# A change to a kernel

A Trainium2 kernel in raw Bass. Each change is traced through the code before it is run; then its result is given, and at the end why.

## The inputs

From the reference program:

~~~python
kernel_name = 'mk_gnn_preln_d4_gnn_r8_113cc4'
~~~

The reference program's inputs, by name, type and shape:

~~~text
x: float32 [12500, 64]
src: int32 [400000]
dst: int32 [400000]
edge_weight: float32 [400000]
L0_gnn_W1: float32 [128, 64]
L0_gnn_b1: float32 [64]
L0_gnn_W2: float32 [64, 64]
L0_gnn_b2: float32 [64]
L1_gnn_W: float32 [64, 64]
L1_gnn_b: float32 [64]
L2_gnn_W1: float32 [128, 64]
L2_gnn_b1: float32 [64]
L2_gnn_W2: float32 [128, 64]
L2_gnn_b2: float32 [64]
L3_gnn_W_self: float32 [64, 64]
L3_gnn_b_self: float32 [64]
L3_gnn_W_neigh: float32 [64, 64]
L3_gnn_b_neigh: float32 [64]
~~~

## The kernel

This version passes the check below. Parts that the changes do not touch are left out, as marked.

~~~python
import concourse.bass as bass
from concourse import mybir
from contextlib import ExitStack
N, E, D = 12500, 400000, 64
P = 128
TILES = -(-N // P)
ROWS = P * TILES
LANE = E // P
K = 25
R = 5
BLOCKS = LANE // K
VL = 5
JJ = K // VL
VLEN = LANE // VL
ROUND = 1.5 * 2.0 ** 23
ITERS = BLOCKS // R
HG = 5
HBUF = 5
CH = 128
NCHUNK = E // CH
VS = 16
VB = P // VS
CW = VB * 4
GB = 4
DG = 31
RH = TILES // 2
SLICES = [(h, a, 9 if a == 40 else 8) for h in range(2) for a in range(0, 48, 8)]
BYTE_BUFS, WIDE_BUFS = 4, 3
WIDENS = "ADADAADADAAD"
HIST = [range(0, VS), range(VS, K)]
SKIP = 20000.0
AHEAD = 3
CHUNK = 25
PIVOTS = LANE // CHUNK
NT = 7
NGROUPS = TILES // NT
SG = 512
GMAX = 880
UG = 4
UNITS = GMAX // UG
RW = 98
CLEAR_COLS, CLEAR_ROWS, CLEAR_FIRST = 280, 10, 8
MSG_OF = (0, 1, 2, 0, 1)
SUB_ROWS = SG // P
FULL = 3.4028234663852886e38
LAST_ROWS = N - (P - 1) * TILES
BEYOND = 2.0 * E
def build(nc, x, src, dst, edge_weight, l0_w1, l0_b1, l0_w2, l0_b2, l1_w, l1_b,
          l2_w1, l2_b1, l2_w2, l2_b2, l3_ws, l3_bs, l3_wn, l3_bn, out):
    f32, bf16, i32, u8 = mybir.dt.float32, mybir.dt.bfloat16, mybir.dt.int32, mybir.dt.uint8
    ALU, ACT, AX = mybir.AluOpType, mybir.ActivationFunctionType, mybir.AxisListType
    assert E % CH == 0 and ROWS + NCHUNK + 1 <= GB * DG * P <= BLOCKS * P and DG % 2 == 1
    assert K == JJ * VL and VLEN == BLOCKS * JJ and VL * E + LANE < 2 ** 24
    assert N <= ROWS and E == P * LANE and LANE == K * R * ITERS and BLOCKS == R * ITERS
    assert (E + TILES * (SG - 1)) // SG <= GMAX and UNITS % 4 == 0 and GMAX * SG * RW == P * ((BLOCKS - R) * CLEAR_ROWS + (R - 1) * CLEAR_FIRST) * CLEAR_COLS
    ctx = ExitStack()
    with ctx:
        def sb(name, shape, dt=f32):
            return ctx.enter_context(nc.sbuf_tensor(name, shape, dt))
        def ps(name, shape):
            return ctx.enter_context(nc.psum_tensor(name, shape, f32))
        sems = {}
        def sem(name):
            if name not in sems:
                sems[name] = ctx.enter_context(nc.semaphore(name))
            return sems[name]
        def dram(name, shape, dt=f32):
            return nc.dram_tensor(name, shape, dt).ap()
        tab_edge_a = dram("tab_edge_a", (ROWS, D))
        tab_edge_b = dram("tab_edge_b", (ROWS, D))
        x_pad = dram("x_pad", (ROWS, D))
        counts = [dram(f"counts{h}", (BLOCKS, P, RH, P), u8) for h in range(2)]
        agg = dram("agg", (ROWS, D))
        k_lin, r_lin = dram("k_lin", (E,)), dram("r_lin", (E,))
        kr = dram("kr", (NCHUNK + P, 2 * CH))
        rel_lin, node_lin = dram("rel_lin", (P * P,), bf16), dram("node_lin", (P * P,))
        keep_lin, mark_lin = dram("keep_lin", (P * P,)), dram("mark_lin", (P * P,))
        chunk_lin = dram("chunk_lin", (P, P), i32)
        tab_last = dram("tab_last", (ROWS, D))
        edge_rows = dram("edge_rows", (E, D))
        first_rows = dram("first_rows", (E, D))
        q_lin = dram("q_lin", (E,))
        records_flat = dram("records", (GMAX * SG * RW,))
        records = records_flat.rearrange("(n f) -> n f", f=RW)
        sums = dram("sums", (P * (GMAX + 1), D))
        by_lane = sums.rearrange("(p g) f -> p g f", p=P)
        e_src, e_dst = dram("e_src", (E, 1), i32), dram("e_dst", (E, 1), i32)
        e_weight = dram("e_weight", (E, 1))
        places = dram("places", (ROWS + P, 1))
        X = sb("X", [P, TILES, D])
        HM = sb("HM", [P, 2, TILES, D])
        H, M = HM[:, 0, :, :], HM[:, 1, :, :]
        dst_f = sb("dst_f", [P, LANE])
        keep = sb("keep", [P, LANE])
        RF = sb("RF", [P, 2 * R * K * D])
        half = R * K * D
        ring = RF[:, 0:half].rearrange("p (r k f) -> p r k f", r=R, k=K)
        fill = RF[:, half:2 * half].rearrange("p (r k f) -> p r k f", r=R, k=K)
        idx = sb("idx", [P, R, K], i32)
        idx2 = sb("idx2", [P, R, K], i32)
        rblk, qblk = sb("rblk", [P, R, K]), sb("qblk", [P, R, K])
        wblk = sb("wblk", [P, R, K])
        mblk = sb("mblk", [P, 2, K])
        rtwice = sb("rtwice", [P, K, 2], bf16)
        inrank, atbase = sb("inrank", [P, K]), sb("atbase", [P, K])
        ident_b = sb("ident_b", [P, P], bf16)
        laneg_i = sb("laneg_i", [P, 1], i32)
        endg_i = sb("endg_i", [P, TILES], i32)
        laneg = sb("laneg", [P, 1])
        dupjunk = sb("dupjunk", [P, 2, 4, P], bf16)
        hT = sb("hT", [P, 2, 512])
        eqw = sb("eqw", [P, 2, 4, P])
        pivots = sb("pivots", [P, 5 * PIVOTS])
        hq, hr, ht, pivot, hi_f = (pivots[:, k * PIVOTS:(k + 1) * PIVOTS] for k in range(5))
        hi = hi_f.bitcast(i32)
# ... lines 116 to 119 left out
        before = sb("before", [P, P])
# ... lines 121 to 265 left out
        def wait(e, name, n):
            if not (isinstance(n, int) and n <= 0):
                e.wait_ge(sem(name), n)
        def gate(e):
            e.sem_inc(sem("gate_" + e.engine.name), 1)
# ... lines 271 to 436 left out
            def column(c):
                wait(e, "g_settled", c)
                gate(e)
                ch(e.tensor_copy(c_dst[:, :], raw_dst[:, bass.ds(c, 1)]))
                ch(e.tensor_copy(c_src[:, :], raw_src[:, bass.ds(c, 1)]))
                ch(e.tensor_copy(c_w[:, :], raw_w[:, bass.ds(c, 1)]))
                ch(e.tensor_copy(c_dst_f[:, :], c_dst[:, :]))
                e.sem_inc(sem("g_column"), 1)
                wait(e, "g_spread", c + 1)
                gate(e)
                ch(e.scalar_tensor_tensor(out=match[:, 0, :], in0=pa[:, :], scalar=c_dst_f[:, 0:1],
                                          in1=earlier[:, :], op0=ALU.is_equal, op1=ALU.mult,
                                          accum_out=c_rank[:, :]))
                ch(e.scalar_tensor_tensor(out=match[:, 1, :], in0=pa[:, :], scalar=c_dst_f[:, 0:1],
                                          in1=before[:, :], op0=ALU.is_equal, op1=ALU.mult,
                                          accum_out=c_after[:, :]))
                ch(e.tensor_scalar(c_after[:, :], c_after[:, :], 0.0, None, ALU.is_gt))
                ch(e.tensor_tensor(c_step[:, :], spare[:, :], c_dst_f[:, :], ALU.subtract))
                ch(e.tensor_tensor(c_step[:, :], c_step[:, :], c_after[:, :], ALU.mult))
                ch(e.tensor_tensor(c_home[:, :], c_step[:, :], c_dst_f[:, :], ALU.add))
                wait(e, "g_next", c * 16 + 16)
                gate(e)
                ch(e.tensor_tensor(c_pos[:, :], c_next[:, :], c_rank[:, :], ALU.add))
                ch(e.scalar_tensor_tensor(out=c_new[:, :], in0=c_next[:, :], scalar=1.0, in1=c_rank[:, :],
                                          op0=ALU.add, op1=ALU.add))
                ch.clear()
                e.sem_inc(sem("g_placed"), 1)
            each_column(e, column)
            e.wait_ge(sem("g_moved"), 96)
            lane_tables(e, ch)
            ch.clear()
        def sort_tensor(e):
            count_tensor(e, "hg", 0, SGRP, True)
            with e.Fori(1, SITERS) as i:
                count_tensor(e, "hg", i * SGRP, SGRP, False)
            e.wait_ge(sem("g_counted"), 1)
            e.matmul(pa[:, 0:1], before[:, :], col["tot"][:, :], start=True, stop=True)\
                .then_inc(sem("g_offset"), 1)
            def column(c):
                wait(e, "g_column", c + 1)
                gate(e)
                e.matmul(pa[:, :], c_dst_f[:, 0:1].broadcast_to([P, P]), ident[:, :], start=True, stop=True)\
                    .then_inc(sem("g_spread"), 1)
            each_column(e, column)
        def sort_gpsimd(e):
            e.dma_start(raw_src, lanes(src)).then_inc(sem("g_moved"), 16)
            e.dma_start(raw_w, lanes(edge_weight)).then_inc(sem("g_moved"), 16)
            e.wait_ge(sem("g_table"), 1)
            e.dma_start(places[0:ROWS, :].rearrange("(p t) o -> p (t o)", p=P), stat["tmp"][:, :])\
                .then_inc(sem("g_moved"), 16)
            e.dma_start(places[ROWS:ROWS + P, :], zero_row[:, 0:1]).then_inc(sem("g_moved"), 16)
            e.wait_ge(sem("g_moved"), 64)
            def column(c):
                wait(e, "g_column", c + 1)
                gate(e)
                e.indirect_dma_start(out=c_next[:, :], out_offset=None, in_=places[:, :],
                                     in_offset=bass.IndirectOffsetOnAxis(ap=c_dst[:, 0:1], axis=0))\
                    .then_inc(sem("g_next"), 16)
                wait(e, "g_placed", c + 1)
                gate(e)
                for table, where, value in ((e_dst, c_pos, c_dst), (e_src, c_pos, c_src),
                                            (e_weight, c_pos, c_w), (places, c_home, c_new)):
                    e.indirect_dma_start(out=table[:, :],
                                         out_offset=bass.IndirectOffsetOnAxis(ap=where[:, 0:1], axis=0),
                                         in_=value[:, :], in_offset=None).then_inc(sem("g_put"), 16)
                e.wait_ge(sem("g_put"), 64)
                e.sem_clear(sem("g_put"))
                e.sem_inc(sem("g_settled"), 1)
            each_column(e, column)
            e.dma_start(raw_dst, dst_l).then_inc(sem("g_moved"), 16)
            e.dma_start(prev_i[1:P, :], dst_l[0:P - 1, LANE - 1:LANE], allow_slow_non_contiguous=True)\
                .then_inc(sem("g_moved"), 16)
            e.wait_ge(sem("g_moved"), 96)
        def lane_tables(e, ch):
            ch(e.tensor_copy(first_i[:, :], raw_dst[:, 0:LANE:VLEN]))
            ch(e.tensor_copy(dst_f[:, :], raw_dst))
            ch(e.tensor_copy(col["first"][:, :], first_i[:, 0:1]))
            ch(e.tensor_copy(col["prev"][:, :], prev_i[:, :]))
        def gather_slot(e, i, r, table):
            b = i * R + r
            if isinstance(i, int):
                e.wait_ge(sem("first_indices"), 16 * R)
            else:
                wait(e, f"indexed{r}", i * 16)
            gate(e)
            for j in range(K):
                if j in (3, 5, 8, 10, 13, 15, 18, 20, 23) and not (isinstance(b, int) and b < 3):
                    wait(e, "batched", b * (VB + 2) + (j * 2 // 5 - 3 * (VB + 2)))
                    gate(e)
                e.indirect_dma_start(out=ring[:, r, j, :], out_offset=None, in_=table[:, :],
                                     in_offset=bass.IndirectOffsetOnAxis(ap=idx[:, r, own(j):own(j) + 1], axis=0))\
                    .then_inc(sem(f"moved{r}"), 16)
        def own(j):
            return j % VL * JJ + j // VL
        def index_load(e, i, r):
            e.dma_start(by_part(idx[:, r, :]), by_part(src_l)[:, :, bass.ds((i * R + r) * JJ, JJ)])\
                .then_inc(sem("first_indices" if isinstance(i, int) else f"indexed{r}"), 16)
        def key_load(e, i, r):
            b = i * R + r
            first = e.value_load(chunk0[0:1, bass.ds(b, 1)], min_val=0, max_val=NCHUNK)
            e.dma_start(crow[:, r, :], kr[bass.ds(first, P), :]).then_inc(sem(f"first{r}"), 16)
            e.dma_start(rel[:, r, :], brow(rel_lin[bass.ds(b * P, P)])).then_inc(sem(f"first{r}"), 16)
            e.dma_start(less[0:1, r, :], node_lin[bass.ds(b * P, P)].rearrange("(a n) -> a n", a=1))\
                .then_inc(sem(f"first{r}"), 16)
        def pass_index(e, i, r):
            wait(e, f"moved{r}", i * (16 * K))
            gate(e)
            wait(e, "scanned", i * R + (r - R + 2))
            gate(e)
            wait(e, f"stored{r}", i * 16)
            gate(e)
            index_load(e, i, r)
            key_load(e, i, r)
        def pass_store(e, b, i, r):
            wait(e, "scanned", b + 1)
            e.dma_start(lrows(edge_rows)[:, bass.ds(b * K, K), :], ring[:, r, :, :])\
                .then_inc(sem(f"stored{r}"), 16)
        def pair_onehots(e, to, values, m):
            n = values.shape[1]
            return e.tensor_tensor(to[:, 0:n // 2, :, :],
                                   number[:, 0:m, :].unsqueeze(1).broadcast_to([P, n // 2, m, 2]),
                                   values.rearrange("p (g k) -> p g k", k=2).unsqueeze(2).broadcast_to([P, n // 2, m, 2]),
                                   ALU.is_equal)
        def row_onehots(e, to, twice, m):
            n = twice.shape[1]
            return e.tensor_tensor(to[:, 0:n, :].rearrange("p k (q h) -> p k q h", h=2),
                                   iota_b[:, 0:m].rearrange("p (q h) -> p q h", h=2).unsqueeze(1)
                                   .broadcast_to([P, n, m // 2, 2]),
                                   twice.unsqueeze(2).broadcast_to([P, n, m // 2, 2]), ALU.is_equal)
        def load_masks(e, chain, i, r):
            chain(e.tensor_copy(mblk[:, 0, :].rearrange("p (c v) -> p c v", v=VL), masks_in((i * R + r) * JJ)))
        def masks_in(c):
            return keep[:, :].rearrange("p (v c) -> p c v", v=VL)[:, bass.ds(c, JJ), :]
        def columns(buf, r, c):
            return buf[:, r, c * VL:(c + 1) * VL, :]
        def earlier_columns(buf, r, c):
            return columns(buf, r, c - 1) if c else columns(buf, (r - 1) % R, JJ - 1)
        def groups(e, body):
            for g in range(3):
                body(g, g % 2)
            with e.Fori(2, DG // 2 + 1) as j:
                body(j * 2 - 1, 1)
                body(j * 2, 0)
        def widened(n, s):
            who = WIDENS[s]
            return "widened_" + who, n * WIDENS.count(who) + (WIDENS[:s].count(who) + 1)
        def widen(e, n, s):
            nr = SLICES[s][2]
            wait(e, f"slice_in{s % BYTE_BUFS}", n * (16 * len(SLICES) // BYTE_BUFS) + (s // BYTE_BUFS * 16 + 16))
            wait(e, "slice_used", n * len(SLICES) + (s - WIDE_BUFS + 1))
            gate(e)
            to, of = wide[s % WIDE_BUFS][:, 0:GB * nr * P], narrow[s % BYTE_BUFS][:, 0:GB * nr * P]
            if WIDENS[s] == "A":
                e.activation(to, of, ACT.Copy).then_inc(sem("widened_A"), 1)
            else:
                e.tensor_copy(to, of).then_inc(sem("widened_D"), 1)
        def dense_sync(e, l):
            wait(e, "planed", l * NGROUPS + 1)
            def group(g, u):
                n = g + l * DG
                wait(e, "rows_scanned", n - 1)
                gate(e)
                e.dma_start(scan_k[u], brow(keep_lin[bass.ds(g * (GB * P), GB * P)])).then_inc(sem(f"keep_in{u}"), 16)
                for s, (h, a, nr) in enumerate(SLICES):
                    if isinstance(g, int) and g == 0 and s == BYTE_BUFS - 1:
                        wait(e, "planed", (l + 1) * NGROUPS)
                    m = n - 1 if s < BYTE_BUFS else n
                    wait(e, *widened(m, (s - BYTE_BUFS) % len(SLICES)))
                    gate(e)
                    e.dma_start(narrow[s % BYTE_BUFS][:, 0:GB * nr * P].rearrange("p (b c) -> p b c", b=GB),
                                counts[h][bass.ds(g * GB, GB), :, a:a + nr, :].rearrange("b q r k -> q b (r k)"))\
                        .then_inc(sem(f"slice_in{s % BYTE_BUFS}"), 16)
            groups(e, group)
            for u in range(2):
                e.wait_ge(sem(f"scattered{u}"), 16 * GB * (DG // 2 + 1 - u) * (l + 1))
            e.dma_start(M, nrows(agg)).then_inc(sem("agg_in"), 16)
        def dense_tensor(e, l):
            def turn_rows(n, u):
                wait(e, "rows_scanned", n + 1)
                wait(e, "rows_out", n)
                gate(e)
                for k in range(GB):
                    last = e.matmul(bk[1][:, k * D:(k + 1) * D], scan_t[u][:, k * P:(k + 1) * P], two_eye[:, :],
                                    start=True, stop=True)
                last.then_inc(sem("rows_turned"), 1)
            def high_mid(u, t, part):
                for k in range(2):
                    last = e.matmul(tp[u][k * D:(k + 1) * D, :], hi_mid[:, t, k * D:(k + 1) * D], part,
                                    start=t == 0, stop=t == TILES - 1, skip_group_check=True)
                return last
            def rest_of(u, t, part):
                k = t % 2
                return e.matmul(om[u][k * D:(k + 1) * D, :], low[:, t, :], part,
                                start=t < 2, stop=t >= TILES - 2, skip_group_check=True)
            def group(g, u):
# ... lines 632 to 739 left out
        def fix_gpsimd(e):
            for r in range(R):
                e.wait_ge(sem(f"stored{r}"), 16 * ITERS)
# ... lines 743 to 805 left out
        def wait_messages_moved(e, i, r):
            if r < 2:
                wait(e, f"moved{r + 3}", i * (16 * K) + 16 * ITERS * K)
            elif r == 2:
                wait(e, "moved2", i * (16 * K) + 16 * ITERS * K)
            else:
                wait(e, f"moved{r - 3}", i * (16 * K) + (16 * ITERS * K + 16 * K))
# ... lines 813 to 825 left out
        def _(e):
# ... lines 827 to 852 left out
            for r in range(R):
                index_load(e, 0, r)
# ... lines 855 to 918 left out
            for r in range(R):
                e.wait_ge(sem(f"moved{r}"), 16 * ITERS * (2 * K))
# ... lines 921 to 943 left out
        def _(e):
# ... lines 945 to 989 left out
            def body4(i):
                for r in range(R):
                    wait(e, "targets", i * R + (r + 1))
                    gate(e)
                    for j in range(K):
                        e.indirect_dma_start(out=records[:, :],
                                             out_offset=bass.IndirectOffsetOnAxis(ap=idx2[:, r, j:j + 1], axis=0),
                                             in_=msgs[MSG_OF[r]][:, j, :], in_offset=None).then_inc(sem(f"moved{r}"), 16)
# ... lines 998 to 1006 left out
        def _(e):
# ... lines 1008 to 1252 left out
            def open_slot(b, r, i):
                settle(fill_chain)
                e.sem_inc(sem("filled0"), 1)
                wait(e, f"moved{r}", i * (16 * K) + 16 * K)
# ... lines 1257 to 1277 left out
            def slot0(b, r, i, nb, nr, ni):
# ... lines 1279 to 1297 left out
                e.sem_inc(sem("scanned"), 1)
# ... lines 1299 to 1434 left out
            def body4(i):
                for r in range(R):
# ... lines 1437 to 1461 left out
                    wait(e, f"moved{r}", i * (16 * K) + 16 * ITERS * K)
# ... lines 1463 to 1789 left out
~~~

## The check

Each version is built for the chip and then run in the instruction-level simulator with its race detector on. The run must end, and the outputs must be finite and agree with the reference within bounds. A version can fail by a data race, a semaphore race, a deadlock, NaN or inf, wrong values, a read of memory that it has not written, or a refusal by the build. The simulator fills memory that was never written with NaN and refuses most reads of bytes that still belong to an earlier tile. The race detector takes semaphore waits and drains, with what follows from them, as order. Queue order serves between TensorE's matmuls and transposes, except in the row-tile case below; on another engine it does not order a compute instruction's write after an earlier compute instruction's read, whatever the distance. It also counts as data races, when nothing orders them, two engines on one PSUM bank and 32-partition quadrant, reads included; two matmuls from different row tiles of one tiling mode into one bank and quadrant; and two Pool instructions in which different Q7 cores both read or both write the same 16 partitions, the cores being counted from each operand's start partition. A wait on an engine's compute instruction covers its earlier compute instructions. Most reads of SBUF or PSUM bytes last written under another tensor's name are refused, padding included.

## Change 1, to the kernel above

~~~diff
--- before.py
+++ after.py
@@ -30,6 +30,7 @@
 HIST = [range(0, VS), range(VS, K)]
 SKIP = 20000.0
 AHEAD = 3
+DEEP = 3
 CHUNK = 25
 PIVOTS = LANE // CHUNK
 NT = 7
@@ -523,6 +524,9 @@
                 if j in (3, 5, 8, 10, 13, 15, 18, 20, 23) and not (isinstance(b, int) and b < 3):
                     wait(e, "batched", b * (VB + 2) + (j * 2 // 5 - 3 * (VB + 2)))
                     gate(e)
+                if j >= DEEP:
+                    wait(e, f"moved{r}", i * (16 * K) + 16 * (j - DEEP + 1))
+                    gate(e)
                 e.indirect_dma_start(out=ring[:, r, j, :], out_offset=None, in_=table[:, :],
                                      in_offset=bass.IndirectOffsetOnAxis(ap=idx[:, r, own(j):own(j) + 1], axis=0))\
                     .then_inc(sem(f"moved{r}"), 16)
~~~

### Trace

1. Hunk 1 adds the Python constant `DEEP = 3` and touches no buffer. Hunk 2 sits in `gather_slot`. For `j >= DEEP` it adds, on the issuing queue, a wait on `moved{r}` for `i*(16*K) + 16*(j - DEEP + 1)` and a `gate(e)`. The wait comes before the indirect DMA that writes `ring[:, r, j, :]` and increments `moved{r}` by 16. No tile, bank, shape or index changes.

2. Names and operands. `DEEP` is a module integer, defined before use. `moved{r}` already exists through `sem()`. The wait value is an affine expression in `i`, the same form as the `batched` wait and as `moved{r}` in `pass_index`. `gate(e)` adds one to `gate_gpsimd`, whose use is otherwise not printed. Nothing new is read from memory, so no unwritten bytes are involved.

3. Can the wait be unreachable? With K = 25, a gather slot contributes 400 to `moved{r}`. First trip, `i = 0`, `r = 0`: gathers j = 0, 1, 2 are issued without the new wait and raise `moved0` to at most 48. At j = 3 the wait is for 16. At j = 4 it is for 32, with 64 issued. At j = 24 it is for 16*22 = 352, with 384 issued. The target is always two DMAs below what is already issued.

4. Middle and last trips. At `i = 10`, slot r has 4000 from ten earlier gathers, and at j = 3 the wait is for 4016 with 4048 issued. LANE = 3125, BLOCKS = 125 and ITERS = 25, so the last `i` is 24: the base is 9600 and the j = 24 wait is for 9952, with 9984 issued. Message increments to the same semaphores come in `body4`, and the scan-side waits there start from `16*ITERS*K` = 10000, so they follow the gathers. The counts agree and no deadlock arises from the new waits themselves.

5. Does the throttle form a cycle with `batched`? The new wait needs only DMAs already issued on this queue, and they finish without any other engine. It delays later gathers but holds nothing that they need. That suspicion closes on the issue order in the loop.

6. Which increments can meet the wait? At j = 3, `i = 0`, three DMAs are outstanding on `moved0`: j = 0, j = 1 and j = 2. Each posts 16 single increments, one from each of 16 SDMA engines as that engine's share lands. Nothing between those three issues waits for a completion; the `batched` wait comes only at j = 3 and counts another engine's work. The DMA page of the Trainium skill says that two DMAs in flight on one semaphore can pass a threshold through the later one's early completions, and that same-queue DMAs are not ordered in completion. So value 16 may be j = 0 whole, or shares of j = 0, 1 and 2 mixed. The same holds at j = 4: 32 is waited for, up to 64 is outstanding, and the 16 already passed need not be those of j = 0.

7. Does an earlier wait fix the set? In later trips `pass_index` waits `moved{r}` at `i*(16*K)`, which is the full total of that slot's previous gathers. That closes the base, but not the 16 to 352 added above it inside the slot. The printed waits on this semaphore otherwise use complete totals, such as `i*(16*K) + 16*K` in `open_slot`, `i*(16*K) + 16*ITERS*K` in `body4`, and `16*ITERS*(2*K)` at the end. In each, every increment issued so far in that slot is needed, so the set is unique. `g_put` at 64 likewise needs all four of its DMAs. The new wait is the one taken below the issued total.

8. Is there a data fault too? The wait guards no buffer: `ring[:, r, j, :]` differs per j, and the reader still waits for the complete slot in `open_slot`. Extra waits remove no order. Values would stay right even if the wait passed early, so neither a data race nor wrong values follows.

9. Weighing. Deadlock, values and unwritten reads close on the counts above. What remains is a partial threshold on a semaphore with three DMAs in flight, met by differing increments from the first slot's j = 3 onward, on every schedule. The forecast is that the race detector reports a semaphore race on `moved0` in the first gathers. The doubt is whether the detector takes the Pool queue's DMAs as completing in order; the Trainium skill states that they do not.

Verdict before the run: it fails with a semaphore race (chance of passing: 22 in 100).

### Result

The version failed with a semaphore race.

~~~text
SemaphoreRace: Pool (I-2725) waits for semaphore $129 moved0 >= 16, which can be met by Pool (I-2717) (incremented it to 16) and also by Pool (I-2723) (incremented it to 48): on hardware the wait may pass after either.
~~~

## Trying a fix

Step 6 found this fault: at j = 3 Pool waits for moved0 >= 16 while the gathers I-2717 to I-2723 have taken it to 48. The repair must wait for the slot's whole issued total, 16*j, at every DEEP-th j, which needs no new semaphore.

~~~diff
--- before.py
+++ after.py
@@ -525,6 +525,6 @@
                     wait(e, "batched", b * (VB + 2) + (j * 2 // 5 - 3 * (VB + 2)))
                     gate(e)
-                if j >= DEEP:
-                    wait(e, f"moved{r}", i * (16 * K) + 16 * (j - DEEP + 1))
+                if j and j % DEEP == 0:
+                    wait(e, f"moved{r}", i * (16 * K) + 16 * j)
                     gate(e)
                 e.indirect_dma_start(out=ring[:, r, j, :], out_offset=None, in_=table[:, :],
~~~

At j = 3, 6, up to 24 the target equals everything issued on that slot's semaphore, 48 to 384 above the base, so only one set of increments can meet it, and later increments are issued after the wait. At most DEEP gathers of a slot stay in flight. Every counted DMA is already issued, so no deadlock follows. The reader's total of 400 per slot is unchanged. The remaining risk is the left-out callers and the use of the gate count, though fewer gates are added than before. Chance of passing: 91 in 100.

The patched version passed the check.

The run confirms that waiting for `16 * j` at every third `j` removes the race; the patched version was not run on a chip. This cures the fault: each passed wait now means that all gathers so far issued in the slot have landed. It gives up the sliding window: a slot's gathers go in groups of three, with j = 24 alone in the last, and within the slot each group drains before the next starts. The try's "must" is too strong: draining is more order than a window of three needs, and a separate semaphore for each value of `j % DEEP` could keep the window. That was not tried. No other printed place needs mending.

## Why change 1 failed

The deciding rule is on the DMA page of the Trainium skill: each DMA posts its increments as its engines finish, so a threshold below the total in flight on one semaphore does not say which DMA finished.

Before the change the printed waits on `moved{r}` asked for complete totals only, as in `pass_index` and `open_slot`, so one set of increments could meet each of them.

On a chip the wait could likewise pass after a mixture of the three gathers. It guards no buffer, though. Each j writes its own `ring[:, r, j, :]`, and the reader's wait in `open_slot` asks for the full `i * (16 * K) + 16 * K`. The printed code thus shows a loose throttle and no damaged data, so only the checker objects. Not run on a chip.

The trace in hindsight. The forecast was right, and step 6 decided it.

One side remark in step 6 is false: "the `batched` wait comes only at j = 3". For `i = 0`, `r = 0`, b is the integer 0, so `not (isinstance(b, int) and b < 3)` skips that wait in this slot altogether. The finding does not depend on it. Step 6 also says that at j = 4 "up to 64 is outstanding": 64 is issued, but the wait at j = 3 has already seen 16 of it, so at most 48 is outstanding. In step 2 the name `gate_gpsimd` is a guess: the code takes it from `e.engine.name`, whose value is not printed, and the message calls the engine Pool.

Recounted and correct: 352 against 384 at j = 24, 4016 against 4048 at `i = 10`, 9952 against 9984 at `i = 24`, and 10000 for `16*ITERS*K`.

The first result settles the doubt in step 9: the detector does not take Pool's DMAs as completing in order. Step 8's claim that the data stay right follows from the code; the failing run did not test it. The patched version passed, so no second fault was hidden behind the first.

To carry over. When a change adds a wait on a semaphore shared by several DMAs, look at each increment that the wait does not count. It is safe if it is ordered after the wait, or after the increments that the wait counts. If it is ordered after neither and can help meet the wait in place of a counted one, the wait is a semaphore race, even if it only throttles the queue.
